# A change to a kernel

A Trainium2 kernel in raw Bass. Each change is traced through the code before it is run; then its result is given, and at the end why.

## The inputs

From the reference program:

~~~python
kernel_name = 'mk_sandwich_d1_jaxref_r4_17c95f'
~~~

The reference program's inputs, by name, type and shape:

~~~text
L0_attn_hidden_states: float32 [2, 2048, 256]
L0_attn_Wq: float32 [256, 256]
L0_attn_bq: float32 [256]
L0_attn_Wk: float32 [256, 256]
L0_attn_bk: float32 [256]
L0_attn_Wv: float32 [256, 256]
L0_attn_bv: float32 [256]
L0_attn_Wo: float32 [768, 256]
L0_attn_bo: float32 [256]
L0_attn_Wg: float32 [256, 3]
L0_attn_bg: float32 [3]
L0_attn_Wc: float32 [1024, 256]
L0_attn_bc: float32 [256]
L0_attn_Ws: float32 [256, 1]
L0_attn_bs: float32 [1]
L0_ffn_wqkv: float32 [2, 256, 1536]
L0_ffn_q_scale: float32 [2, 64]
L0_ffn_k_scale: float32 [2, 64]
L0_ffn_wo: float32 [2, 512, 256]
L0_ffn_ln_g: float32 [2, 256]
L0_ffn_ln_b: float32 [2, 256]
L0_ffn_w1: float32 [2, 256, 1364]
L0_ffn_b1: float32 [2, 1364]
L0_ffn_w2: float32 [2, 682, 256]
L0_ffn_b2: float32 [2, 256]
~~~

## The kernel

This version passes the check below. Parts that the changes do not touch are left out, as marked.

~~~python
from contextlib import ExitStack
import numpy as np
import concourse.bass as bass
from concourse import mybir
ALU = mybir.AluOpType
ACT = mybir.ActivationFunctionType
F32 = mybir.dt.float32
F32R = mybir.dt.float32r
AX_X = mybir.AxisListType.X
P = 128
B, N, D = 2, 2048, 256
DC = D // P
NB = B * N // P
BPB = N // P
GB = 4
NG = NB // GB
GPB = NG // B
GT = GB * P
RATIO, SEL, WIN = 4, 128, 64
# ... lines 20 to 25 stand in the diff
QK_SCALE = 8.0
HID = 682
FC = 6
FW = 114
BIG = 1e25
MARK = -3.4e38
# ... lines 32 to 35 left out
def hs_slot(t):
    return t + t // BPB
def build(nc, x0, Wq, bq, Wk, bk, Wv, bv, Wo, bo, Wg, bg, Wc, bc, Ws, bs,
          wqkv, q_scale, k_scale, wo, ln_g, ln_b, w1, b1, w2, b2, rope_base, out):
    with ExitStack() as ctx:
        base = [(nc.sbuf_base + 63) // 64 * 64]
        def place(name, shape, dt=F32):
            size = 4 * int(np.prod(shape[1:]))
            at = base[0]
            base[0] += (size + 31) // 32 * 32
            assert base[0] <= nc.sbuf_top, (name, base[0])
            return nc.alloc_sbuf_tensor_at(name, shape, dt, offset=at)
        def sem(name):
            return ctx.enter_context(nc.semaphore(name))
        x_sb = place("x_sb", [P, NB, D])
        hs_attn = place("hs_attn", [P, NB + B, P])
        hs_ffn = place("hs_ffn", [P, NB + B, P])
        ident = place("ident", [P, P])
# ... lines 54 to 56 left out
        neg_half = place("neg_half", [P, 16])
        warm = place("warm", [P, 1])
        raw = place("raw", [P, 3, 1536])
# ... lines 60 to 92 left out
        pT = place("pT", [P, 2, 4 * P])
        oT = place("oT", [P, INNER // P, P])
        base[0] = rope_at
# ... lines 96 to 99 left out
        base[0] = work_base
# ... lines 101 to 107 left out
        base[0] = wqkv_at
# ... lines 109 to 113 left out
        base[0] = stage0_base
        xnT = place("xnT", [P, DC, B * N])
        wq_sb = place("wq_sb", [P, DC, D])
        wk_sb = place("wk_sb", [P, DC, D])
        wv_sb = place("wv_sb", [P, DC, D])
        wc_sb = place("wc_sb", [P, RATIO * DC, D])
        wo3_sb = place("wo3_sb", [P, 3 * DC, D])
        wsg_sb = place("wsg_sb", [P, DC, 36])
        bsg_sb = place("bsg_sb", [P, 1])
        bqkc_sb = place("bqkc_sb", [P, 3, DC])
        bv_bc = place("bv_bc", [P, D])
        bo_bc = place("bo_bc", [P, D])
        rows = place("rows", [64, N])
        left = place("left", [64, N])
        place_row = place("place_row", [64, N])
        top8 = place("top8", [64, 8])
        iota1 = place("iota1", [P, P])
        turned = raw[:, 2, 0:BPB * 64].rearrange("p (c n) -> p c n", n=64)
# ... lines 132 to 137 stand in the diff
        x_in = place("x_in", [P, 2, GB, D])
        xn_st = place("xn_st", [P, GB, D])
# ... lines 140 to 161 stand in the diff
        kTc = place("kTc", [P, DC, NCOMP])
        vc = place("vc", [P, NCOMP // P, D])
        pc = place("pc", [P, NCOMP])
        pTc = place("pTc", [P, NCOMP // P, NCOMP])
# ... lines 166 to 171 stand in the diff
        phase_done = sem("phase_done")
        waited = sem("waited")
# ... lines 174 to 185 left out
            return type(n) is not int or 0 <= n - lag < NB
        def follows(b, n):
# ... lines 188 to 193 stand in the diff
            eng.drain().then_inc(phase_done, 1)
        def await_phase(eng, n):
# ... lines 196 to 200 left out
        w_loaded = sem("w_loaded")
# ... lines 202 to 204 left out
        l_stat_step = sem("l_stat_step")
        l_eps = sem("l_eps")
# ... lines 207 to 213 stand in the diff
        m_scaled = sem("m_scaled")
        m_norm = sem("m_norm")
        x1_made = sem("x1_made")
        x1_stats = sem("x1_stats")
        x1_aggr = sem("x1_aggr")
        x1_step = sem("x1_step")
        x1_root = sem("x1_root")
        x_made = sem("x_made")
# ... lines 222 to 226 left out
        x1_stored = sem("x1_stored")
        hs_moved = sem("hs_moved")
        row_t_ps = sem("row_t_ps")
# ... lines 230 to 251 stand in the diff
        pos_ps = sem("pos_ps")
        pos_ready = sem("pos_ready")
# ... lines 254 to 331 left out
        small_loaded = sem("small_loaded")
# ... lines 333 to 340 left out
        x0_b = x0.rearrange("b (t p) d -> (b t) p d", p=P)
        out_b = out.rearrange("b (t p) d -> (b t) p d", p=P)
        def group_of(dram, g):
            return dram[bass.ds(g * GB, GB), :, :].rearrange("t p d -> p t d")
        def col(v):
# ... lines 346 to 352 stand in the diff
        @block.sync
        def _(sp):
            def load_rope_operands(lay):
# ... lines 356 to 362 stand in the diff
                sp.sem_inc(started, 1)
            sp.wait_ge(rows_zero, 2)
# ... lines 365 to 369 left out
            for w_sb, w in ((wq_sb, Wq), (wk_sb, Wk), (wv_sb, Wv)):
                sp.dma_start(w_sb[:], w.rearrange("(c p) n -> p c n", p=P)).then_inc(w_loaded, 16)
            sp.dma_start(wo3_sb[:], Wo.rearrange("(c p) n -> p c n", p=P)).then_inc(w_loaded, 16)
# ... lines 373 to 378 stand in the diff
                for i in range(2):
                    sp.wait_ge(l_norm, u * (2 * GB) + (i + 1) * GB)
                    sp.dma_start(x_in[:, i], group_of(x0_b, u * 2 + 2 + i)).then_inc(x_loaded[i], 16)
            sp.dma_start(raw[:, 0:2], wqkv[0].rearrange("(c p) n -> p c n", p=P)).then_inc(raw_attn, 16)
            end_phase(sp, 1)
# ... lines 384 to 409 stand in the diff
            for lay in range(DEPTH):
                end_phase(sp, 4 + 4 * lay)
                sp.dma_start(wo_sb[:], wo[lay].rearrange("(c p) n -> p c n", p=P)).then_inc(wo_loaded, 16)
                sp.dma_start(ln_gb[:, 0], col(ln_g[lay])).then_inc(wo_loaded, 16)
                sp.dma_start(ln_gb[:, 1], col(ln_b[lay])).then_inc(wo_loaded, 16)
# ... lines 415 to 417 left out
                sp.dma_start(b2_sb[:], b2[lay].rearrange("(o n) -> o n", o=1).broadcast_to([P, D])).then_inc(wo_loaded, 16)
                sp.dma_start(raw[:, 0:2, 0:2 * HID], w1[lay].rearrange("(c p) n -> p c n", p=P)).then_inc(raw_ffn, 16)
                raw_w2 = raw[:, 2, :].rearrange("p (c n) -> p c n", n=D)
# ... lines 421 to 469 left out
        def _(pool):
# ... lines 471 to 502 left out
            def inverse_root(var, out_ap, eps, ready, n_ready, stepped, n_step, done, width):
                pool.wait_ge(ready, n_ready)
                settle(pool)
                pool.tensor_scalar(out_ap, var, eps, None, ALU.add).then_inc(stepped, 1)
                pool.wait_ge(stepped, n_step)
                settle(pool)
                pool.tensor_tensor(out_ap, out_ap, neg_half[:, 0:width], ALU.pow).then_inc(done, 1)
            with pool.Fori(0, NG // 2) as u:
                for i in range(2):
                    g = u * 2 + i
                    inverse_root(l_mv[:, i, :, 1], l_rstd[:, i], 1e-5, l_stats, (g + 1) * GB, l_eps, g + 1, l_rs, GB)
            end_phase(pool, 1)
            for b in range(B):
                pool.wait_ge(sel_used, (b + 1) * BPB)
# ... lines 517 to 551 stand in the diff
                settle(pool)
                pool.tensor_scalar(sc_x[:, 0, 0], qk_sc[:, 0], -QK_SCALE, None, ALU.mult).then_inc(sc_made, 1)
                pool.tensor_copy(sc_x[:, 0, 1], qk_sc[:, 1]).then_inc(sc_made, 1)
                for i, s in ((0, QK_SCALE), (1, -1.0)):
# ... lines 556 to 562 stand in the diff
                end_phase(pool, 4 + 4 * lay)
                k0 = lay * NB
                def stage_h(b):
# ... lines 566 to 569 left out
                    pool.tensor_copy(h_in[:, 0], x_sb[:, b, 0:P]).then_inc(h_staged, 1)
                    pool.tensor_copy(h_in[:, 1], hs_attn[:, b + b // BPB, :]).then_inc(h_staged, 1)
# ... lines 572 to 677 left out
        def _(act):
            act.wait_ge(consts_ready, 1)
            act.activation(warm[:], warm[:], ACT.Exp).then_inc(gate_exp, 1)
            for b in range(B):
                with act.Fori(0, GPB) as gg:
                    g = gg + b * GPB
                    for c in range(DC):
                        act.wait_ge(xnT_ps, 1 + 2 * g + c + 1)
                        settle(act)
                        act.activation(xnT[:, c, bass.ds(g * GT, GT)], bank[:, c], ACT.Copy).then_inc(xnT_ready, 1)
# ... lines 688 to 691 left out
                    act.activation(rows[32 * b:32 * b + 4, bass.ds(gg * GT, GT)], bank[32 * b:32 * b + 4, 2],
                                   ACT.Identity, bias=bsg_sb[32 * b:32 * b + 4, :]).then_inc(rows_ready, 1)
            end_phase(act, 1)
            act.wait_ge(row_t_ready, 1)
# ... lines 696 to 701 stand in the diff
                    if T == NCOMP:
                        act.activation(tokT[:, m, 0:T], bank[:, m, 0:T], ACT.Identity, bias=bqkc_sb[:, 2, m:m + 1]).then_inc(tok_ready, 1)
                    else:
                        act.activation(tokT[:, m, 0:T], bank[:, m, 0:T], ACT.Copy).then_inc(tok_ready, 1)
                for i, dst in enumerate((qTc, kTc)):
                    for m in range(DC):
                        act.wait_ge(com_qk_ps, 4 * job + 2 * i + m + 1)
                        act.activation(dst[:, m, 0:T], bank[:, 2 + 2 * i + m, 0:T], ACT.Identity, bias=bqkc_sb[:, i, m:m + 1]).then_inc(com_qk, 1)
                for qb in range(T // P):
                    act.wait_ge(com_nm, n0 + qb + 1)
                    act.activation(pc[:, 0:T], bank[:, 6, 0:T], ACT.Exp, bias=c_max[:, 1:2], scale=SCALE, accum_out=c_max[:, 2:3]).then_inc(com_e, 1)
                    act.wait_ge(com_pt_ps, n0 + qb + 1)
                    act.activation(pTc[:, 0:T // P, qb * P:(qb + 1) * P], bank[:, 7, 0:T].rearrange("p (k q) -> p k q", q=P), ACT.Copy).then_inc(com_pt, 1)
# ... lines 715 to 756 stand in the diff
                act.activation(wqkv_hi[:, c], raw[:, c], ACT.Copy).then_inc(split_hi, 1)
            for lay in range(DEPTH):
                act.wait_ge(x_made, NB)
                act.activation(kT[:, :, 1], zero[:, 0:1, None].broadcast_to([P, HEADS // 2, P]), ACT.Copy).then_inc(kv_zero, 1)
                act.activation(v_sb[:, 1], zero[:].broadcast_to([P, INNER]), ACT.Copy).then_inc(kv_zero, 1)
# ... lines 762 to 969 left out
        def _(pe):
            pe.wait_ge(consts_ready, 1)
            pe.wait_ge(w_small, 16 * 8)
            for b in range(B):
                with pe.Fori(0, GPB) as gg:
                    g = gg + b * GPB
                    pe.wait_ge(l_norm, (g + 1) * GB)
                    for c in range(DC):
                        if c == 0:
                            pe.wait_ge(xnT_ready, 1 + 2 * g)
                        for i in range(GB):
                            tr = pe.transpose(bank[:, c, i * P:(i + 1) * P], xn_st[:, i, c * P:(c + 1) * P], ident[:])
                        tr.then_inc(xnT_ps, 1)
                    pe.wait_ge(xnT_ready, 1 + 2 * g + 2)
                    pe.wait_ge(rows_ready, 1 + g)
                    for c in range(DC):
                        mm = pe.matmul(bank[0:36, 2], wsg_sb[:, c], xnT[:, c, bass.ds(g * GT, GT)],
                                       start=(c == 0), stop=(c == DC - 1))
                    mm.then_inc(rows_ps, 1)
            end_phase(pe, 1)
            for c in range(BPB):
# ... lines 991 to 996 stand in the diff
                    for m in range(DC):
                        for c in range(DC):
                            mm = pe.matmul(bank[:, 2 + 2 * i + m, 0:T], w_sb[:, c, m * P:(m + 1) * P], tokT[:, c, 0:T], start=(c == 0), stop=(c == DC - 1))
                        mm.then_inc(com_qk_ps, 1)
                for kb in range(T // P):
                    for c in range(DC):
                        mm = pe.matmul(bank[:, kb // 2, (kb % 2) * D:(kb % 2 + 1) * D], tokT[:, c, kb * P:(kb + 1) * P], wv_sb[:, c],
                                       start=(c == 0), stop=(c == DC - 1))
                mm.then_inc(com_v_ps, 1)
                pe.wait_ge(com_qk, 4 * (job + 1))
                for qb in range(T // P):
                    n = n0 + qb
                    pe.wait_ge(com_e, n)
                    for c in range(DC):
                        mm = pe.matmul(bank[:, 6, 0:T], qTc[:, c, qb * P:(qb + 1) * P], kTc[:, c, 0:T], start=(c == 0), stop=(c == DC - 1))
# ... lines 1012 to 1014 left out
                    for kb in range(T // P):
                        tr = pe.transpose(bank[:, 7, kb * P:(kb + 1) * P], pc[:, kb * P:(kb + 1) * P], ident[:])
# ... lines 1017 to 1023 left out
            for job, (T, b, at, n0) in enumerate(JOBS):
# ... lines 1025 to 1035 left out
                else:
                    if b == 0:
# ... lines 1038 to 1040 left out
                        for c in range(BPB):
                            tr = pe.transpose(bank[:, 6 + c // 8, (c % 8) * 64:(c % 8) * 64 + 64], place_row[:, c * P:(c + 1) * P], ident[0:64, 0:64])
                        tr.then_inc(pos_ps, 1)
                    for c in range(BPB):
                        n = b * BPB + c
                        pe.wait_ge(sel_made, n + 1)
                        for m in range(DC):
                            mm = pe.matmul(bank[:, m, 0:P], x_sb[:, n, m * P:(m + 1) * P], sel_m[:, n % 2], start=(c == 0), stop=(c == BPB - 1))
# ... lines 1049 to 1052 left out
                attend(job, T, at, n0)
            pe.wait_ge(com_c, len(JOBS))
            for n in range(B * (NCOMP // P)):
                b, qb = divmod(n, NCOMP // P)
                if n:
                    pe.wait_ge(com_add, n)
                terms = [(cT[:, m, n * P:(n + 1) * P], m) for m in range(DC)]
                if qb == 0:
                    at = B * NCOMP + b * P
                    terms += [(cT[:, m, at:at + P], DC + m) for m in range(DC)]
                for i, (c_ap, row) in enumerate(terms):
                    mm = pe.matmul(bank[:, 6, 0:D], c_ap, wo3_sb[:, row], start=(i == 0), stop=(i == len(terms) - 1))
# ... lines 1065 to 1113 stand in the diff
                k0 = lay * NB
                def transposes(b):
# ... lines 1116 to 1411 left out
        def _(dve):
# ... lines 1413 to 1466 left out
            for job, (T, b, at, n0) in enumerate(JOBS):
# ... lines 1468 to 1493 left out
                for qb in range(T // P):
# ... lines 1495 to 1501 left out
                    dve.tensor_scalar(c_max[:, 1:2], c_max[:, 0:1], -SCALE, None, ALU.mult).then_inc(com_nm, 1)
                    dve.wait_ge(com_e, n + 1)
                    dve.reciprocal(c_max[:, 3:4], c_max[:, 2:3]).then_inc(com_f, 1)
                    dve.wait_ge(com_f, 2 * n + 1)
                    which = 0 if T == NCOMP else 1
                    dve.tensor_tensor(c_max[:, 3:4], c_max[:, 3:4], gate[:, qb, b, which:which + 1], ALU.mult).then_inc(com_f, 1)
                    dve.wait_ge(com_f, 2 * n + 2)
                    dve.tensor_scalar(pc[:, 0:T], pc[:, 0:T], c_max[:, 3:4], None, ALU.mult).then_inc(com_p, 1)
            for n in range(B * (NCOMP // P)):
                b, qb = divmod(n, NCOMP // P)
                dve.wait_ge(com_o, n + 1)
                dve.wait_ge(bo_added, b + 1)
                dve.tensor_tensor(x_sb[:, b * BPB + qb], bank[:, 6, 0:D], x_sb[:, b * BPB + qb], ALU.add).then_inc(com_add, 1)
# ... lines 1515 to 1599 stand in the diff
                dve.wait_ge(split_hi, c + 1)
                dve.tensor_tensor(wqkv_lo[:, c], raw[:, c], wqkv_hi[:, c], ALU.subtract)
            for lay in range(DEPTH):
                dve.wait_ge(sc_made, 18 + 6 * (lay + 1))
                cs = raw[:, 2, 0:BPB * 64].rearrange("p (t k d) -> p t k d", t=BPB, k=2)
                for i in range(2):
# ... lines 1606 to 1612 stand in the diff
                k0 = lay * NB
                def lo(b):
# ... lines 1615 to 1622 left out
                    dve.tensor_tensor(hT_lo[:], bank[:, 3, 0:2 * P].rearrange("p (c t) -> p c t", c=DC), hT_hi[:], ALU.subtract).then_inc(hT_lo_ready, 1)
# ... lines 1624 to 1940 left out
    base = (half + 0.4 * DH).astype(np.float64) / (1.4 * DH)
    scale = base[None, :] ** (((t - N // 2) / 64.0).astype(np.float64))[:, None]
# ... lines 1943 to 1955 left out
    args.append(nc.dram_tensor("rope_base", arrays["rope_base"].shape, F32, kind="ExternalInput").ap())
# ... lines 1957 to 1960 left out
~~~

## The check

Each version is built for the chip and then run in the instruction-level simulator with its race detector on. The run must end, and the outputs must be finite and agree with the reference within bounds. A version can fail by a data race, a semaphore race, a deadlock, NaN or inf, wrong values, a read of memory that it has not written, or a refusal by the build. The simulator fills memory that was never written with NaN and refuses most reads of bytes that still belong to an earlier tile.

## Change 1, to the kernel above

~~~diff
--- before.py
+++ after.py
@@ -20,6 +20,8 @@
 NCOMP = N // RATIO
 SCALE = 0.25
 WK = WIN + WIN // 2
+UT = 4 * WIN + WIN // 2
+LATE = 2
 ROUNDS = SEL // 8
 DEPTH, HEADS, DH = 2, 8, 64
 INNER = HEADS * DH
@@ -132,6 +134,9 @@
         gate = place("gate", [P, BPB, B, 3])
         gsum = place("gsum", [P, BPB, B])
         mask_win = place("mask_win", [P, WK])
+        wp_sb = place("wp_sb", [P, DC, D])
+        bp_bc = raw[:, 2, BPB * 64:BPB * 64 + D]
+        bv_col = place("bv_col", [P, DC])
         after_const = base[0]
         base[0] = max(after_const, work_base)
         after_const = base[0]
@@ -140,22 +145,25 @@
         l_bst = place("l_bst", [P, 2, GB, 6])
         l_mv = place("l_mv", [P, 2, GB, 2])
         l_rstd = place("l_rstd", [P, 2, GB])
-        x0_in = x_in[:].rearrange("p a b d -> p (a b) d")
-        m_bst = place("m_bst", [P, 6])
-        m_mv = place("m_mv", [P, 2])
-        m_t = place("m_t", [P, 6])
-        m_scale = place("m_scale", [P, 1])
-        f_bst1 = place("f_bst1", [P, 6])
-        f_mv1 = place("f_mv1", [P, 2])
-        f_r = place("f_r", [P, 1])
-        xw = place("xw", [P, DC, WK])
-        qTw = place("qTw", [P, DC, 2, WIN])
-        kTw = place("kTw", [P, DC, WK])
-        vw = place("vw", [P, D])
-        pw = place("pw", [P, WK])
-        w_max = place("w_max", [P, 4])
-        pTw = place("pTw", [P, P])
-        cTw = place("cTw", [P, DC, P])
+        base[0] = after_const
+        x0_in = place("x0_in", [P, 4, GB, D])
+        hs_st = hs_ffn[:, 9:17, :].rearrange("p (a b) d -> p a b d", a=2)
+        xs_st = place("xs_st", [P, GB, D])
+        m_bst = place("m_bst", [P, 2, 6])
+        m_mv = place("m_mv", [P, 2, GB, 2])
+        m_t = place("m_t", [P, 2, GB])
+        m_scale = place("m_scale", [P, 2, GB])
+        m_shift = place("m_shift", [P, 2, GB])
+        f_bst1 = place("f_bst1", [P, 2, 6])
+        f_mv1 = place("f_mv1", [P, 2, GB, 2])
+        f_r = place("f_r", [P, 2, GB])
+        f_shift = place("f_shift", [P, 2, GB])
+        qTw = place("qTw", [P, 2, DC, 4, 2, WIN])
+        kTw = place("kTw", [P, 2, DC, UT])
+        vw = place("vw", [P, 2, D])
+        pw = place("pw", [P, 2, WK])
+        w_max = place("w_max", [P, 4, 4])
+        pTw = place("pTw", [P, 2, P])
         base[0] = after_const
         tokT = place("tokT", [P, DC, NCOMP])
         qTc = place("qTc", [P, DC, NCOMP])
@@ -166,6 +174,8 @@
         c_max = place("c_max", [P, 4])
         sel_m = place("sel_m", [P, 2, P])
         cT = place("cT", [P, DC, B * NCOMP + B * P])
+        wvT = cT[:, 0, 0:DC * D].rearrange("p (c m) -> p c m", c=DC)
+        bv_rep = cT[:, 1, 0:DC * P].rearrange("p (c m) -> p c m", c=DC)
         bank = ctx.enter_context(nc.psum_tensor("bank", [P, 8, 512], F32))
         x1_dram = nc.dram_tensor("x1_scratch", [NB, P, D], F32, kind="Internal").ap()
         consts_ready = sem("consts_ready")
@@ -188,6 +198,8 @@
             return type(b) is not int or b >= n
         def later(b, n):
             return min(b + n, NB - 1) if type(b) is int else b + n
+        def sin_operand(lay):
+            return pT[:] if lay else hs_ffn[:, 1:9, :].rearrange("p (a s) n -> p a (s n)", a=2)
         def settle(eng):
             eng.sem_inc(waited, 1)
         def arrive(eng):
@@ -207,7 +219,7 @@
         l_rs = sem("l_rs")
         l_norm = sem("l_norm")
         l_copied = sem("l_copied")
-        x0_loaded = sem("x0_loaded")
+        x0_loaded = [sem(f"x0_loaded{i}") for i in range(4)]
         m_stats = sem("m_stats")
         m_aggr = sem("m_aggr")
         m_step = sem("m_step")
@@ -230,22 +242,19 @@
         row_t_ready = sem("row_t_ready")
         gate_step = sem("gate_step")
         gate_exp = sem("gate_exp")
-        win_x = sem("win_x")
-        win_q_ps = sem("win_q_ps")
-        win_k_ps = sem("win_k_ps")
+        wp_ps = sem("wp_ps")
+        wp_ready = sem("wp_ready")
+        win_qk_ps = sem("win_qk_ps")
+        win_qk = sem("win_qk")
         win_v_ps = sem("win_v_ps")
-        win_q = sem("win_q")
-        win_k = sem("win_k")
         win_v = sem("win_v")
         win_s = sem("win_s")
         win_m = sem("win_m")
         win_e = sem("win_e")
         win_f = sem("win_f")
-        win_p = sem("win_p")
+        shift_made = sem("shift_made")
         win_pt_ps = sem("win_pt_ps")
         win_pt = sem("win_pt")
-        win_c_ps = sem("win_c_ps")
-        win_c = sem("win_c")
         win_o = sem("win_o")
         win_add = sem("win_add")
         topk_step = sem("topk_step")
@@ -346,7 +355,7 @@
             return v.rearrange("(c p) -> p c", p=P)
         def row_bc(v):
             return v.rearrange("(o n) -> o n", o=1).broadcast_to([P, v.shape[0]])
-        NLOAD = 10
+        NLOAD = 11
         JOBS = [(NCOMP, 0, 0, 0), (NCOMP, 1, NCOMP, 4), (P, 0, B * NCOMP, 8), (P, 1, B * NCOMP + P, 9)]
         ctx.enter_context(nc.allow_non_contiguous_dma(reason="biases and scales, a few hundred elements"))
         block = ctx.enter_context(nc.Block())
@@ -356,7 +365,7 @@
                 sp.dma_start(qk_sc[:, 0], q_scale[lay].rearrange("(o n) -> o n", o=1).broadcast_to([P, DH])).then_inc(small_loaded, 16)
                 sp.dma_start(qk_sc[:, 1], k_scale[lay].rearrange("(o n) -> o n", o=1).broadcast_to([P, DH])).then_inc(small_loaded, 16)
                 sp.dma_start(raw[:, 2, 0:BPB * 64], rope_base[:, 0]).then_inc(small_loaded, 16)
-                sp.dma_start(pT[:].rearrange("p a n -> p (a n)"), rope_base[:, 1]).then_inc(small_loaded, 16)
+                sp.dma_start(sin_operand(lay).rearrange("p a n -> p (a n)"), rope_base[:, 1]).then_inc(small_loaded, 16)
             for g in range(2):
                 sp.dma_start(x_in[:, g], group_of(x0_b, g)).then_inc(x_loaded[g], 16)
             for started in (l_copied, v_ready, win_add, x_attn, x_ffn, xnT_ps, xnT_ready, rows_ready, nT_ps, nT_lo, *out_stored):
@@ -373,6 +382,7 @@
             sp.dma_start(wc_sb[:], Wc.rearrange("(c p) n -> p c n", p=P)).then_inc(w_loaded, 16)
             for i, v in enumerate((bq, bk, bc)):
                 sp.dma_start(bqkc_sb[:, i], col(v)).then_inc(w_loaded, 16)
+            sp.dma_start(bv_col[:], col(bv)).then_inc(w_loaded, 16)
             sp.dma_start(bv_bc[:], row_bc(bv)).then_inc(w_loaded, 16)
             sp.dma_start(bo_bc[:], row_bc(bo)).then_inc(w_loaded, 16)
             with sp.Fori(0, NG // 2 - 1) as u:
@@ -384,26 +394,27 @@
             end_phase(sp, 2)
             arrive(sp)
             load_rope_operands(0)
-            sp.dma_start(x_in[:, 0], group_of(x0_b, 0)).then_inc(x0_loaded, 16)
-            sp.wait_ge(x0_loaded, 16)
-            sp.dma_start(x_in[:, 1], group_of(x0_b, 1)).then_inc(x0_loaded, 16)
-            def move_group(g, i):
-                sp.wait_ge(x_made, (g + 1) * GB)
-                sp.dma_start(hs_attn[1:P, bass.ds(g * GB + g // GPB, GB), :],
-                             x_sb[0:P - 1, bass.ds(g * GB, GB), P:D]).then_inc(hs_moved, 16)
-                sp.dma_start(hs_attn[0:1, bass.ds(g * GB + g // GPB + 1, GB), :],
-                             x_sb[P - 1:P, bass.ds(g * GB, GB), P:D]).then_inc(hs_moved, 16)
-                sp.dma_start(group_of(x1_dram, g), x_in[:, i]).then_inc(x1_stored, 16)
-            with sp.Fori(0, NG // 2 - 1) as u:
-                for i in range(2):
-                    g = u * 2 + i
-                    move_group(g, i)
-                    sp.wait_ge(x1_stored, 16 * (g + 1))
-                    sp.wait_ge(x0_loaded, 16 * (g + 2))
-                    sp.dma_start(x_in[:, i], group_of(x0_b, g + 2)).then_inc(x0_loaded, 16)
-            move_group(NG - 2, 0)
-            sp.wait_ge(x1_stored, 16 * (NG - 1))
-            move_group(NG - 1, 1)
+            for g in range(4):
+                sp.dma_start(x0_in[:, g], group_of(x0_b, g)).then_inc(x0_loaded[g], 16)
+            def store_x1(g):
+                sp.wait_ge(x1_made, g + 1)
+                sp.dma_start(group_of(x1_dram, g), x0_in[:, g % 4]).then_inc(x1_stored, 16)
+            def move_group(g):
+                sp.wait_ge(shift_made, g + 1)
+                at = g * GB + g // GPB
+                sp.dma_start(hs_attn[1:P, at:at + GB, :], hs_st[0:P - 1, g % 2]).then_inc(hs_moved, 16)
+                sp.dma_start(hs_attn[0:1, at + 1:at + 1 + GB, :], hs_st[P - 1:P, g % 2]).then_inc(hs_moved, 16)
+            def next_x0(g):
+                sp.wait_ge(x_made, (g - 3) * GB)
+                sp.wait_ge(x1_stored, 16 * (g - 1))
+                sp.dma_start(x0_in[:, g % 4], group_of(x0_b, g)).then_inc(x0_loaded[g % 4], 16)
+            for g in range(NG + 2):
+                if g < NG:
+                    store_x1(g)
+                if g >= 2:
+                    if g + 2 < NG:
+                        next_x0(g + 2)
+                    move_group(g - 2)
             sp.wait_ge(x1_stored, 16 * NG)
             sp.wait_ge(hs_moved, 32 * NG)
             await_phase(sp, 3)
@@ -517,35 +528,50 @@
                 pool.tensor_tensor(x_sb[:, b * BPB:(b + 1) * BPB, :], x_sb[:, b * BPB:(b + 1) * BPB, :],
                                    bo_bc[:, None, :].broadcast_to([P, BPB, D]), ALU.add).then_inc(bo_added, 1)
             end_phase(pool, 2)
-            def double_norm_scale(b):
-                pool.wait_ge(m_aggr, b + 1)
-                settle(pool)
-                var = m_mv[:, 1:2]
-                pool.tensor_scalar(m_t[:, 0:1], var, 0.25, 1e-6, ALU.mult, ALU.add).then_inc(m_step, 1)
-                pool.tensor_scalar(m_t[:, 1:2], var, 0.25, None, ALU.mult).then_inc(m_step, 1)
-                pool.wait_ge(m_step, 7 * b + 2)
-                pool.tensor_tensor(m_t[:, 0:1], m_t[:, 0:1], neg_half[:, 0:1], ALU.pow).then_inc(m_step, 1)
-                pool.wait_ge(m_step, 7 * b + 3)
-                pool.tensor_tensor(m_t[:, 2:3], m_t[:, 1:2], m_t[:, 0:1], ALU.mult).then_inc(m_step, 1)
-                pool.wait_ge(m_step, 7 * b + 4)
-                pool.tensor_tensor(m_t[:, 3:4], m_t[:, 2:3], m_t[:, 0:1], ALU.mult).then_inc(m_step, 1)
-                pool.wait_ge(m_step, 7 * b + 5)
-                settle(pool)
-                pool.tensor_scalar(m_t[:, 4:5], m_t[:, 3:4], 1e-5, 4.0, ALU.add, ALU.mult).then_inc(m_step, 1)
-                pool.wait_ge(m_step, 7 * b + 6)
-                pool.tensor_tensor(m_t[:, 5:6], m_t[:, 4:5], neg_half[:, 0:1], ALU.pow).then_inc(m_step, 1)
-                pool.wait_ge(m_step, 7 * b + 7)
-                pool.tensor_tensor(m_scale[:], m_t[:, 5:6], m_t[:, 0:1], ALU.mult).then_inc(m_scaled, 1)
-            def x1_norm_root(b):
-                inverse_root(f_mv1[:, 1:2], f_r[:], 1e-5, x1_aggr, b + 1, x1_step, b + 1, x1_root, 1)
-            double_norm_scale(0)
-            double_norm_scale(1)
-            with pool.Fori(0, NB - 2) as b:
-                x1_norm_root(b)
-                double_norm_scale(b + 2)
+            def sum_scales(g):
+                i = g % 2
+                pool.wait_ge(m_aggr, GB * (g + 1))
+                if g >= 2:
+                    pool.wait_ge(m_norm, GB * (g - 1))
+                var = m_mv[:, i, :, 1]
+                pool.tensor_scalar(m_t[:, 0], var, 1.0 + 1e-5, 4e-11, ALU.mult, ALU.add).then_inc(m_step, 1)
+                pool.wait_ge(m_step, 3 * g + 1)
+                pool.tensor_tensor(m_scale[:, i], m_t[:, 0], neg_half[:, 0:GB], ALU.pow).then_inc(m_step, 1)
+                pool.wait_ge(m_step, 3 * g + 2)
+                pool.tensor_tensor(m_t[:, 1], m_mv[:, i, :, 0], m_scale[:, i], ALU.mult).then_inc(m_step, 1)
+                pool.wait_ge(m_step, 3 * g + 3)
+                pool.tensor_scalar(m_shift[:, i], m_t[:, 1], -1.0, None, ALU.mult).then_inc(m_scaled, 1)
+            def make_x1(g):
+                pool.wait_ge(m_norm, GB * (g + 1))
+                pool.wait_ge(x0_loaded[g % 4], 16 * (g // 4 + 1))
+                pool.tensor_tensor(x0_in[:, g % 4], x0_in[:, g % 4], xs_st[:], ALU.add).then_inc(x1_made, 1)
+            def x1_scales(g):
+                i = g % 2
+                pool.wait_ge(x1_aggr, GB * (g + 1))
+                if g >= 2:
+                    pool.wait_ge(x_made, GB * (g - 1))
+                pool.tensor_scalar(f_r[:, i], f_mv1[:, i, :, 1], 1e-5, None, ALU.add).then_inc(x1_step, 1)
+                pool.wait_ge(x1_step, 3 * g + 1)
+                pool.tensor_tensor(f_r[:, i], f_r[:, i], neg_half[:, 0:GB], ALU.pow).then_inc(x1_step, 1)
+                pool.wait_ge(x1_step, 3 * g + 2)
+                pool.tensor_tensor(f_shift[:, i], f_mv1[:, i, :, 0], f_r[:, i], ALU.mult).then_inc(x1_step, 1)
+                pool.wait_ge(x1_step, 3 * g + 3)
+                pool.tensor_scalar(f_shift[:, i], f_shift[:, i], -1.0, None, ALU.mult).then_inc(x1_root, 1)
+            def shifted(g):
+                pool.wait_ge(x_made, GB * (g + 1))
+                if g:
+                    pool.wait_ge(hs_moved, 32 * g)
+                pool.tensor_copy(hs_st[:, g % 2], x_sb[:, g * GB:(g + 1) * GB, P:D]).then_inc(shift_made, 1)
+            for G in range(1, NG + 5):
+                if 0 <= G - 2 < NG - LATE:
+                    make_x1(G - 2)
+                if G - 1 < NG:
+                    sum_scales(G - 1)
+                if 0 <= G - 3 < NG:
+                    x1_scales(G - 3)
+                if 0 <= G - 4 < NG:
+                    shifted(G - 4)
             arrive(pool)
-            x1_norm_root(NB - 2)
-            x1_norm_root(NB - 1)
             await_phase(pool, 3)
             for lay in range(DEPTH):
                 pool.wait_ge(small_loaded, 64 * (lay + 1))
@@ -556,7 +582,7 @@
                     pool.tensor_scalar(sc_x[:, 1, i, 0:32], qk_sc[:, i, 32:64], s, None, ALU.mult).then_inc(sc_made, 1)
                     pool.tensor_scalar(sc_x[:, 1, i, 32:64], qk_sc[:, i, 0:32], -s, None, ALU.mult).then_inc(sc_made, 1)
                 pool.wait_ge(sc_made, 18 + 6 * (lay + 1))
-                sn = pT[:].rearrange("p a (t k d) -> p (a t) k d", k=2, d=32)
+                sn = sin_operand(lay).rearrange("p a (t k d) -> p (a t) k d", k=2, d=32)
                 for i, h in ((0, 0), (0, 1), (1, 0)):
                     pool.tensor_tensor(rope[:, :, 1, i, 32 * h:32 * h + 32], sn[:, :, i, :],
                                        sc_x[:, 1, i, 32 * h:32 * h + 32][:, None, :].broadcast_to([P, BPB, 32]), ALU.mult)
@@ -696,6 +722,12 @@
             act.activation(gate[:, :, 0], turned[:, :, 1:4], ACT.Exp, scale=-1.0).then_inc(gate_exp, 1)
             act.activation(gate[:, :, 1], turned[:, :, 33:36], ACT.Exp, scale=-1.0).then_inc(gate_exp, 1)
             act.wait_ge(w_loaded, 16 * NLOAD)
+            act.activation(bv_rep[:], bv_col[:, :, None].broadcast_to([P, DC, P]), ACT.Copy).then_inc(wp_ready, 1)
+            act.wait_ge(wp_ps, 1)
+            act.activation(wvT[:], bank[:, 2].rearrange("p (c m) -> p c m", c=DC), ACT.Copy).then_inc(wp_ready, 1)
+            act.wait_ge(wp_ps, 2)
+            act.activation(wp_sb[:], bank[:, 3].rearrange("p (c n) -> p c n", c=DC), ACT.Copy).then_inc(wp_ready, 1)
+            act.activation(bp_bc[:], bank[:, 4, 0:D], ACT.Copy).then_inc(wp_ready, 1)
             for job, (T, b, at, n0) in enumerate(JOBS):
                 act.wait_ge(tok_ps, job + 1)
                 for m in range(DC):
@@ -715,42 +747,59 @@
                 act.wait_ge(com_c_ps, job + 1)
                 act.activation(cT[:, :, at:at + T], bank[:, 0:2, 0:T], ACT.Copy).then_inc(com_c, 1)
             end_phase(act, 2)
-            def token(j):
-                return (j % NB) // BPB * N + (j % BPB) * WIN
-            def win_front(j):
-                if type(j) is not int or j:
-                    act.wait_ge(win_v_ps, j)
-                settle(act)
-                act.activation(xw[:], xnT[:, :, bass.ds(token(j), WK)], ACT.Copy).then_inc(win_x, 1)
-            def win_qk(j):
-                act.wait_ge(win_q_ps, j + 1)
-                if type(j) is not int or j:
-                    act.wait_ge(win_s, j)
-                for m in range(DC):
-                    for w in range(2):
-                        act.activation(qTw[:, m, w, :], bank[:, 0, m * WK + w * WIN // 2:m * WK + w * WIN // 2 + WIN],
-                                       ACT.Identity, bias=bqkc_sb[:, 0, m:m + 1]).then_inc(win_q, 1)
-                act.wait_ge(win_k_ps, j + 1)
-                for m in range(DC):
-                    act.activation(kTw[:, m], bank[:, 1, m * WK:(m + 1) * WK],
-                                   ACT.Identity, bias=bqkc_sb[:, 1, m:m + 1]).then_inc(win_k, 1)
+            def unit_out(k):
+                h, u = divmod(k, 4)
+                m = u % DC
+                act.wait_ge(win_qk_ps, k + 1)
+                if h >= 2:
+                    act.wait_ge(win_s, 4 * (h - 1))
+                if u < DC:
+                    act.activation(qTw[:, h % 2, m, :, 0, :], bank[:, k % 2, 0:4 * WIN].rearrange("p (j t) -> p j t", t=WIN),
+                                   ACT.Identity, bias=bqkc_sb[:, 0, m:m + 1])
+                    act.activation(qTw[:, h % 2, m, :, 1, :], bank[:, k % 2, WIN // 2:UT].rearrange("p (j t) -> p j t", t=WIN),
+                                   ACT.Identity, bias=bqkc_sb[:, 0, m:m + 1]).then_inc(win_qk, 1)
+                else:
+                    act.activation(kTw[:, h % 2, m], bank[:, k % 2, 0:UT], ACT.Identity, bias=bqkc_sb[:, 1, m:m + 1]).then_inc(win_qk, 1)
             def win_exp(j):
                 act.wait_ge(win_m, j + 1)
-                act.activation(pw[:], pw[:], ACT.Exp, bias=w_max[:, 0:1], scale=-1.0,
-                               accum_out=w_max[:, 2:3]).then_inc(win_e, 1)
-            win_qk(0)
-            win_front(0)
+                act.activation(pw[:, j % 2], pw[:, j % 2], ACT.Exp, bias=w_max[:, j % 4, 0:1], scale=-1.0,
+                               accum_out=w_max[:, j % 4, 2:3]).then_inc(win_e, 1)
+            def win_turned(j):
+                act.wait_ge(win_pt_ps, j + 1)
+                if j >= 2:
+                    act.wait_ge(win_o, j - 1)
+                act.activation(pTw[0:WK, j % 2], bank[0:WK, 4, 0:P], ACT.Copy).then_inc(win_pt, 1)
+            def norm_sum(b):
+                g, r = divmod(b, GB)
+                act.wait_ge(m_scaled, g + 1)
+                if g:
+                    act.wait_ge(x1_made, g)
+                act.activation(xs_st[:, r], x_sb[:, b, :], ACT.Identity, bias=m_shift[:, g % 2, r:r + 1],
+                               scale=m_scale[:, g % 2, r:r + 1]).then_inc(m_norm, 1)
+            def norm_x1(b):
+                g, r = divmod(b, GB)
+                act.wait_ge(x1_root, g + 1)
+                act.activation(x_sb[:, b, :], x0_in[:, g % 4, r], ACT.Identity, bias=f_shift[:, g % 2, r:r + 1],
+                               scale=f_r[:, g % 2, r:r + 1]).then_inc(x_made, 1)
+            for k in range(5):
+                unit_out(k)
             win_exp(0)
-            win_qk(1)
-            win_front(1)
-            with act.Fori(0, NB) as j:
-                act.wait_ge(win_pt_ps, j + 1)
-                act.activation(pTw[0:WK, :], bank[0:WK, 4, 0:P], ACT.Copy).then_inc(win_pt, 1)
-                act.wait_ge(win_c_ps, j + 1)
-                act.activation(cTw[:], bank[:, 5, 0:2 * P].rearrange("p (m q) -> p m q", m=DC), ACT.Copy).then_inc(win_c, 1)
-                win_exp(j + 1)
-                win_front(j + 2)
-                win_qk(j + 2)
+            for n in range(NB + 18):
+                g, r = divmod(n, GB)
+                if n + 1 < NB:
+                    win_exp(n + 1)
+                if n < NB:
+                    win_turned(n)
+                if n + 5 < NB:
+                    unit_out(n + 5)
+                if r >= 2 and 0 <= n - 6 < NB:
+                    b = (n - 6) // GB * GB + 2 * (r - 2)
+                    norm_sum(b)
+                    norm_sum(b + 1)
+                if r < 2 and 0 <= n - 16 < NB:
+                    b = (n - 16) // GB * GB + 2 * r
+                    norm_x1(b)
+                    norm_x1(b + 1)
             end_phase(act, 3)
             act.wait_ge(raw_attn, 16)
             for c in range(DC):
@@ -991,6 +1040,18 @@
                 tr = pe.transpose(bank[:, 6 + c // 8, (c % 8) * 64:(c % 8) * 64 + 64], rows[:, c * P:(c + 1) * P], ident[0:64, 0:64])
             tr.then_inc(row_t_ps, 1)
             pe.wait_ge(w_loaded, 16 * NLOAD)
+            for c in range(DC):
+                for m in range(DC):
+                    tr = pe.transpose(bank[:, 2, (c * DC + m) * P:(c * DC + m + 1) * P], wv_sb[:, m, c * P:(c + 1) * P], ident[:])
+            tr.then_inc(wp_ps, 1)
+            pe.wait_ge(wp_ready, 2)
+            for m in range(DC):
+                for c in range(DC):
+                    pe.matmul(bank[:, 3, m * D:(m + 1) * D], wvT[:, c, m * P:(m + 1) * P], wo3_sb[:, 2 * DC + c], start=(c == 0), stop=(c == DC - 1))
+            for c in range(DC):
+                mm = pe.matmul(bank[:, 4, 0:D], bv_rep[:, c], wo3_sb[:, 2 * DC + c], start=(c == 0), stop=(c == DC - 1))
+            mm.then_inc(wp_ps, 1)
+            pe.wait_ge(wp_ready, 4)
             def attend(job, T, at, n0):
                 pe.wait_ge(tok_ready, 2 * (job + 1))
                 for i, w_sb in enumerate((wq_sb, wk_sb)):
@@ -1065,49 +1126,56 @@
                 mm.then_inc(com_o, 1)
             end_phase(pe, 2)
             def token(j):
-                return (j % NB) // BPB * N + (j % BPB) * WIN
-            def win_qk(j):
-                for i, w_sb in enumerate((wq_sb, wk_sb)):
-                    for m in range(DC):
-                        for c in range(DC):
-                            mm = pe.matmul(bank[:, i, m * WK:(m + 1) * WK], w_sb[:, c, m * P:(m + 1) * P], xnT[:, c, bass.ds(token(j), WK)],
-                                           start=(c == 0), stop=(c == DC - 1))
-                    mm.then_inc((win_q_ps, win_k_ps)[i], 1)
-            def win_values(j, c):
-                if c == 0:
-                    pe.wait_ge(win_x, j + 1)
-                    if type(j) is not int or j:
-                        pe.wait_ge(win_v, j)
-                mm = pe.matmul(bank[0:WK, 2, 0:D], xw[:, c], wv_sb[:, c], start=(c == 0), stop=(c == DC - 1))
-                if c == DC - 1:
-                    mm.then_inc(win_v_ps, 1)
+                return j // BPB * N + j % BPB * WIN
+            def unit(k):
+                h, u = divmod(k, 4)
+                m = u % DC
+                w_sb = (wq_sb, wk_sb)[u // DC]
+                if k >= 2:
+                    pe.wait_ge(win_qk, k - 1)
+                for c in range(DC):
+                    mm = pe.matmul(bank[:, k % 2, 0:UT], w_sb[:, c, m * P:(m + 1) * P], xnT[:, c, token(4 * h):token(4 * h) + UT],
+                                   start=(c == 0), stop=(c == DC - 1))
+                mm.then_inc(win_qk_ps, 1)
+            def win_values(j):
+                if j >= 2:
+                    pe.wait_ge(win_v, j - 1)
+                for c in range(DC):
+                    mm = pe.matmul(bank[0:WK, 2 + j % 2, 0:D], xnT[:, c, token(j):token(j) + WK], wp_sb[:, c], start=(c == 0), stop=(c == DC - 1))
+                mm.then_inc(win_v_ps, 1)
             def win_scores(j):
-                pe.wait_ge(win_q, 4 * j + 4)
-                pe.wait_ge(win_k, 2 * j + 2)
+                pe.wait_ge(win_qk, 4 * (j // 4) + 4)
+                if j:
+                    pe.wait_ge(win_m, j)
+                i, s = j // 4 % 2, j % 4
                 for m in range(DC):
-                    mm = pe.matmul(bank[:, 3, 0:WK], qTw[:, m].rearrange("p a b -> p (a b)"), kTw[:, m], start=(m == 0), stop=(m == DC - 1))
+                    mm = pe.matmul(bank[:, 5, 0:WK], qTw[:, i, m, s].rearrange("p a b -> p (a b)"), kTw[:, i, m, s * WIN:s * WIN + WK],
+                                   start=(m == 0), stop=(m == DC - 1))
                 mm.then_inc(win_s, 1)
-            win_qk(0)
-            win_values(0, 0)
-            win_values(0, 1)
+            def win_turn(j):
+                pe.wait_ge(win_e, j + 1)
+                if j:
+                    pe.wait_ge(win_pt, j)
+                pe.transpose(bank[0:WK, 4, 0:P], pw[:, j % 2], ident[:]).then_inc(win_pt_ps, 1)
+            def win_out(j):
+                pe.wait_ge(win_pt, j + 1)
+                pe.wait_ge(win_v, j + 1)
+                if j >= 2:
+                    pe.wait_ge(win_add, 1 + j - 1)
+                pe.matmul(bank[:, 6 + j % 2, 0:D], pTw[0:WK, j % 2], vw[0:WK, j % 2], start=True, stop=True).then_inc(win_o, 1)
+            for k in range(5):
+                unit(k)
+            win_values(0)
             win_scores(0)
-            win_qk(1)
-            with pe.Fori(0, NB) as j:
-                pe.wait_ge(win_p, j + 1)
-                pe.transpose(bank[0:WK, 4, 0:P], pw[:], ident[:]).then_inc(win_pt_ps, 1)
-                win_values(j + 1, 0)
-                pe.wait_ge(win_pt, j + 1)
-                for m in range(DC):
-                    mm = pe.matmul(bank[:, 5, m * P:(m + 1) * P], vw[0:WK, m * P:(m + 1) * P], pTw[0:WK, :], start=True, stop=True)
-                mm.then_inc(win_c_ps, 1)
-                win_values(j + 1, 1)
-                win_scores(j + 1)
-                win_qk(j + 2)
-                pe.wait_ge(win_c, j + 1)
-                pe.wait_ge(win_add, 1 + j)
-                for m in range(DC):
-                    mm = pe.matmul(bank[:, 6, 0:D], cTw[:, m], wo3_sb[:, 2 * DC + m], start=(m == 0), stop=(m == DC - 1))
-                mm.then_inc(win_o, 1)
+            for n in range(NB):
+                if n + 1 < NB:
+                    win_scores(n + 1)
+                if n + 5 < NB:
+                    unit(n + 5)
+                win_turn(n)
+                if n + 1 < NB:
+                    win_values(n + 1)
+                win_out(n)
             end_phase(pe, 3)
             for lay in range(DEPTH):
                 end_phase(pe, 4 + 4 * lay)
@@ -1515,85 +1583,68 @@
             end_phase(dve, 2)
             def win_values(j):
                 dve.wait_ge(win_v_ps, j + 1)
-                if type(j) is not int or j:
-                    dve.wait_ge(win_c_ps, j)
-                dve.tensor_tensor(vw[0:WK, :], bank[0:WK, 2, 0:D], bv_bc[0:WK, :], ALU.add).then_inc(win_v, 1)
+                if j >= 2:
+                    dve.wait_ge(win_o, j - 1)
+                dve.tensor_tensor(vw[0:WK, j % 2], bank[0:WK, 2 + j % 2, 0:D], bp_bc[0:WK, :], ALU.add).then_inc(win_v, 1)
             def win_hide(j):
                 dve.wait_ge(win_s, j + 1)
-                if type(j) is not int or j:
-                    dve.wait_ge(win_pt_ps, j)
-                settle(dve)
-                dve.tensor_tensor_reduce(pw[:], bank[:, 3, 0:WK], mask_win[:], -SCALE, 3e38, ALU.add, ALU.min, w_max[:, 0:1]).then_inc(win_m, 1)
+                if j >= 2:
+                    dve.wait_ge(win_pt_ps, j - 1)
+                dve.tensor_tensor_reduce(pw[:, j % 2], bank[:, 5, 0:WK], mask_win[:], -SCALE, 3e38, ALU.add, ALU.min, w_max[:, j % 4, 0:1]).then_inc(win_m, 1)
             def win_inverse(j):
                 dve.wait_ge(win_e, j + 1)
-                dve.reciprocal(w_max[:, 3:4], w_max[:, 2:3]).then_inc(win_f, 1)
-            def win_weigh(j):
-                dve.wait_ge(win_f, j + 1)
-                dve.tensor_scalar(pw[:], pw[:], w_max[:, 3:4], gate[:, j % BPB, (j % NB) // BPB, 2:3], ALU.mult, ALU.mult).then_inc(win_p, 1)
+                dve.reciprocal(w_max[:, j % 4, 3:4], w_max[:, j % 4, 2:3]).then_inc(win_f, 1)
+            def win_gate(j):
+                dve.wait_ge(win_f, 2 * j + 1)
+                dve.tensor_tensor(w_max[:, j % 4, 1:2], w_max[:, j % 4, 3:4], gate[:, j % BPB, j // BPB, 2:3], ALU.mult).then_inc(win_f, 1)
             def win_add_up(j):
                 dve.wait_ge(win_o, j + 1)
-                dve.tensor_tensor(x_sb[:, j, :], bank[:, 6, 0:D], x_sb[:, j, :], ALU.add).then_inc(win_add, 1)
+                dve.wait_ge(win_f, 2 * j + 2)
+                dve.scalar_tensor_tensor(x_sb[:, j, :], bank[:, 6 + j % 2, 0:D], w_max[:, j % 4, 1:2], x_sb[:, j, :], ALU.mult, ALU.add).then_inc(win_add, 1)
             def sum_stats(b):
                 dve.wait_ge(win_add, 1 + b + 1)
-                settle(dve)
-                dve.bn_stats(m_bst[:], x_sb[:, b, :]).then_inc(m_stats, 1)
+                dve.bn_stats(m_bst[:, b % 2], x_sb[:, b, :]).then_inc(m_stats, 1)
             def sum_moments(b):
                 dve.wait_ge(m_stats, b + 1)
-                settle(dve)
-                dve.bn_aggr(m_mv[:], m_bst[:]).then_inc(m_aggr, 1)
-            def norm_sum(b):
-                dve.wait_ge(m_scaled, b + 1)
-                dve.tensor_scalar(xn_st[:, 0], x_sb[:, b, :], m_mv[:, 0:1], m_scale[:], ALU.subtract, ALU.mult).then_inc(m_norm, 1)
-            def make_x1(b):
-                dve.wait_ge(m_norm, b + 1)
-                dve.wait_ge(x0_loaded, 16 * (b // GB + 1))
-                dve.tensor_tensor(x0_in[:, b % (2 * GB), :], x0_in[:, b % (2 * GB), :], xn_st[:, 0], ALU.add).then_inc(x1_made, 1)
+                if b >= 2 * GB:
+                    dve.wait_ge(m_scaled, b // GB - 1)
+                dve.bn_aggr(m_mv[:, b // GB % 2, b % GB], m_bst[:, b % 2]).then_inc(m_aggr, 1)
+            def make_x1(g):
+                dve.wait_ge(m_norm, GB * (g + 1))
+                dve.wait_ge(x0_loaded[g % 4], 16 * (g // 4 + 1))
+                dve.tensor_tensor(x0_in[:, g % 4], x0_in[:, g % 4], xs_st[:], ALU.add).then_inc(x1_made, 1)
             def x1_moments(b):
-                dve.wait_ge(x1_made, b + 1)
-                settle(dve)
-                dve.bn_stats(f_bst1[:], x0_in[:, b % (2 * GB), :]).then_inc(x1_stats, 1)
+                dve.wait_ge(x1_made, b // GB + 1)
+                dve.bn_stats(f_bst1[:, b % 2], x0_in[:, b // GB % 4, b % GB]).then_inc(x1_stats, 1)
             def x1_aggregate(b):
                 dve.wait_ge(x1_stats, b + 1)
-                settle(dve)
-                dve.bn_aggr(f_mv1[:], f_bst1[:]).then_inc(x1_aggr, 1)
-            def norm_x1(b):
-                dve.wait_ge(x1_root, b + 1)
-                dve.tensor_scalar(x_sb[:, b, :], x0_in[:, b % (2 * GB), :], f_mv1[:, 0:1], f_r[:], ALU.subtract, ALU.mult).then_inc(x_made, 1)
-            def window_step(j, before):
-                win_values(j + 1)
-                win_hide(j + 1)
-                if before >= 2:
-                    x1_moments(j - 2)
-                win_inverse(j + 1)
-                if before >= 2:
-                    x1_aggregate(j - 2)
-                win_weigh(j + 1)
-                win_add_up(j)
-                if before >= 1:
-                    norm_sum(j - 1)
-                sum_stats(j)
-                if before >= 1:
-                    make_x1(j - 1)
-                sum_moments(j)
-                if before >= 2:
-                    norm_x1(j - 2)
+                if b >= 2 * GB:
+                    dve.wait_ge(x1_root, b // GB - 1)
+                dve.bn_aggr(f_mv1[:, b // GB % 2, b % GB], f_bst1[:, b % 2]).then_inc(x1_aggr, 1)
             win_values(0)
             win_hide(0)
-            win_inverse(0)
-            win_weigh(0)
-            window_step(0, 0)
-            window_step(1, 1)
-            with dve.Fori(2, NB) as j:
-                window_step(j, 2)
+            for n in range(NB + 18):
+                if n + 1 < NB:
+                    win_hide(n + 1)
+                if n % GB == 0 and NG - LATE <= n // GB - 2 < NG:
+                    make_x1(n // GB - 2)
+                if 1 <= n <= NB:
+                    win_add_up(n - 1)
+                if n < NB:
+                    win_inverse(n)
+                if 9 <= n < NB + 9:
+                    x1_moments(n - 9)
+                if 1 <= n <= NB:
+                    sum_stats(n - 1)
+                if n < NB:
+                    win_gate(n)
+                if n + 1 < NB:
+                    win_values(n + 1)
+                if 9 <= n < NB + 9:
+                    x1_aggregate(n - 9)
+                if 1 <= n <= NB:
+                    sum_moments(n - 1)
             arrive(dve)
-            x1_moments(NB - 2)
-            x1_aggregate(NB - 2)
-            norm_sum(NB - 1)
-            make_x1(NB - 1)
-            norm_x1(NB - 2)
-            x1_moments(NB - 1)
-            x1_aggregate(NB - 1)
-            norm_x1(NB - 1)
             dve.wait_ge(x_made, NB)
             await_phase(dve, 3)
             for c in range(DC):
@@ -1606,7 +1657,7 @@
                     for h in range(2):
                         dve.tensor_tensor(rope[:, :, 0, i, 32 * h:32 * h + 32], cs[:, :, i, :],
                                           sc_x[:, 0, i, 32 * h:32 * h + 32][:, None, :].broadcast_to([P, BPB, 32]), ALU.mult)
-                sn = pT[:].rearrange("p a (t k d) -> p (a t) k d", k=2, d=32)
+                sn = sin_operand(lay).rearrange("p a (t k d) -> p (a t) k d", k=2, d=32)
                 dve.tensor_tensor(rope[:, :, 1, 1, 32:64], sn[:, :, 1, :],
                                   sc_x[:, 1, 1, 32:64][:, None, :].broadcast_to([P, BPB, 32]), ALU.mult)
                 end_phase(dve, 4 + 4 * lay)
~~~

### Trace

1. Hunks in order.
- Constants `UT` = 288 and `LATE` = 2.
- `wp_sb`, `bv_col`, and `bp_bc` in `raw[:, 2, 1024:1280]`.
- The window work area is laid out again: four-slot `x0_in`, `hs_st` in `hs_ffn` slots 9..16, `xs_st`, and doubled statistics and window tiles.
- `wvT`, `bv_rep` lie inside `cT`. `sin_operand(0)` is `hs_ffn` slots 1..8.
- `x0_loaded` becomes four semaphores. New: `wp_*`, `win_qk*`, `shift_made`.
- `NLOAD` = 11.
- SP: store, shift and reload loop. Pool: group scales, `make_x1`, shifts. ACT: Wp setup, unit evacuation, both normalizations. PE: Wp, units, a direct `win_out` (banks 0-1, 2-3, 4, 5, 6-7). DVE: unrolled window and moments.

2. `NLOAD`: five weights, bq, bk, bc, `bv_col`, bv and bo make 5+3+1+2 = 11. The count matches.

3. Are the Wp operands right? The transpose puts Wv[mP+p, cP+n] at `wvT[n, c, mP+p]`. The product over c with `wo3_sb[:, 2*DC + c]` gives rows m of Wv·Wo3 in bank 3, 2·256 = 512 columns, one bank. The m=0 group finishes before m=1 starts, so clearing the has_written bits loses no partial sum. `bv_rep` gives bv·Wo3 on every partition. `wp_ready` counts `bv_rep` 1, `wvT` 2, `wp_sb` 3, `bp_bc` 4; PE waits for 2, then 4, before the jobs reuse banks 2 to 4. `cT` gets its real contents only after `com_c_ps`, after those reads.

4. Is the algebra kept? The old row was gate·softmax·(v+bv)·Wo3. The new one is unnormalized exp times (xn·Wp+bp), scaled per query by gate/sum in `scalar_tensor_tensor`. Queries are the partitions of `bank[:, 6 + j % 2]`, so a `[P, 1]` scalar fits, with one PSUM and one SBUF tensor input. The double-norm scale squared was 1/(4·(t3+1e-5)(v/4+1e-6)), whose denominator expands to v(1+1e-5)+4e-11, the constants now written. Equal.

5. Units: h = 7 starts at token 2048+768 and reads 288 columns, within 4096. The second query view `WIN // 2:UT` has 256 columns. Keys `s*64 + 96` reach 288 at s=3. Unit k reuses bank k%2 after `win_qk` ≥ k-1, which is unit k-2 evacuated. `qTw`/`kTw` slot h%2 is rewritten after `win_s` ≥ 4(h-1), the last score of h-2.

6. Do window slots close? `pw`: hide(j) waits `win_pt_ps` j-1, turn(j-2). `pTw` and `vw`: `win_o` j-1. Bank 2+j%2: `win_v` j-1. Bank 5: `win_m` j. Bank 4: `win_pt` j. Bank 6+j%2: `win_add` ≥ j, and with its initial 1 that is add_up(j-2). `win_f` rises by inverse then gate: 2j+1, 2j+2. `w_max` has four slots, and column 1 is read one trip later. All are covered.

7. Can the window stall? PE at n=3 scores j=4, needing 8 evacuated units: 0..4 initially plus 5, 6, 7 at n=0..2, and ACT emits unit 7 at n=2. At n=7, 12 are needed and unit 11 came at n=6. ACT unit 8 waits `win_s` 4, given at PE n=2. PE out(31) waits `win_add` 31, from DVE n=30. It moves.

8. ACT groups: `norm_sum` takes b=0,1 at n=6, 2,3 at n=7, and 30,31 at n=35. `norm_x1` takes 0,1 at n=16 and 30,31 at n=45, inside range 50. `m_scaled` g+1 needs DVE n=4g+4, before ACT n=4g+6. x1_moments(4g) at DVE n=4g+9 needs `make_x1(g)`, fed by ACT n=4g+7, whose own needs from DVE end at n=4g+7. No cycle there.

9. Could Pool block? At G=g+1 it does make(g-1), sum_scales(g), x1_scales(g-2), shifted(g-3). The last needs ACT n=4g+5, before make(g) at G=g+2. `make_x1(4)` needs reload 4 at SP trip 2, which waits `x_made` 4 and `x1_stored` 48; both follow from Pool G≤4. shifted(5) at G=9 needs move 4 after store(6), and DVE supplies `x1_made` 7 at n=32 from `m_norm` 28 (ACT n=31). shifted(6) needs store(7), from DVE n=36 and ACT n=35. Both proceed.

10. `x1_made` has two producers. Can DVE's seventh increment precede Pool's sixth? ACT `norm_sum(24)` waits `x1_made` ≥ 6, and DVE needs `m_norm` 28. This also protects the single `xs_st`.

11. DMA counts. The Trainium skill's DMA page warns that two in-flight DMAs sharing a semaphore can fill an intermediate count. `next_x0(g)` waits 16(g-1) on `x1_stored` when exactly g-1 stores have been issued, so the wait is for all. `hs_moved` 32g likewise follows g issued pairs. `x0_loaded` is one per slot. The slot's earlier engine readers end by `x_made` ≥ 4(g-3).

12. Statistics reuse: `m_mv` waits `m_scaled`, `f_mv1` waits `x1_root`, `m_scale` waits `m_norm` 4(g-1), `f_r` waits `x_made` 4(g-1). `m_step` and `x1_step` advance three per group, and the waits 3g+1..3g+3 agree.

13. Borrowed places. Rope loads touch `raw[:, 2, 0:1024]`; `bp_bc` starts at 1024. Slots 1..8 and 9..16 of `hs_ffn` are disjoint and skip slots 0 and 17, the batch starts. `at` for g=7 is 29, so the second move ends at slot 33, within 34.

14. Space. The window area is 20480+416+8192+4608+2048+768+64+1024 = 37600 bytes; the compressed area is 16384+2048+8192+32+1024+10240 = 37920, still the larger. Constants grow by 2048+32. Printed tiles before the stage come to 86624, stage constants to 83744; with 37920 the sum is 208288 against roughly 212992, if the stage starts straight after `raw`. Lines 54-56, 60-92 and the bases are left out, so the total stays open.

15. Does anything overwrite `x0_in` during the last store? SP arrives early and waits `x1_stored` for the last store only before its await of phase 3; that wait does not hold ACT at phase 3. ACT writes `wqkv_hi`, then `kT` and `v_sb` after `x_made`. Queue order behind move 6 does not by itself prove that store(7) finished: Pool's wait for `hs_moved` 224 proves it only on the SDMA engines where move 6 posts its increment. The stage area starts at `max(after_const, work_base)`, but the addresses of `kT` and `v_sb` are left out. Slot 3 lies 12 to 16 KiB into the area, where the old `x_in` did not reach. This stays unproven.

16. Weighing: every printed count, slot and bank closes. The riskiest new access is store(7) reading `x0_in` slot 3 against early layer-0 writes; `sp.wait_ge(x1_stored, 16 * NG)` protects whatever follows SP's later phase 4, and the rest depends on unseen addresses and on that order behind move 6. Space is the second doubt. For the reused slots `sp.wait_ge(x1_stored, 16 * (g - 1))` closes the reload. The forecast is a pass.

Verdict before the run: it passes the check (chance of passing: 70 in 100).

### Result

The version passed the check.

## Why change 1 passed

A near version failed with a semaphore race:

~~~text
SemaphoreRace: Pool (I-833) waits for semaphore $134 hs_moved >= 32, which can be met by SP (I-256) (incremented it to 16), SP (I-257) (incremented it to 32) and also by SP (I-264) (incremented it to 48), SP (I-265) (incremented it to 64): on hardware the wait may pass after either.
~~~

From that version to this one:

~~~diff
--- before.py
+++ after.py
@@ -560,6 +560,6 @@
             def shifted(g):
                 pool.wait_ge(x_made, GB * (g + 1))
-                if g >= 2:
-                    pool.wait_ge(hs_moved, 32 * (g - 1))
+                if g:
+                    pool.wait_ge(hs_moved, 32 * g)
                 pool.tensor_copy(hs_st[:, g % 2], x_sb[:, g * GB:(g + 1) * GB, P:D]).then_inc(shift_made, 1)
             for G in range(1, NG + 5):
~~~

The easiest place to break was the two-slot `hs_st` with its one semaphore `hs_moved`. Each move issues two DMAs, 32 in all. `shifted(g)` now runs `pool.wait_ge(hs_moved, 32 * g)` before its copy. At that point `shift_made` is g, so SP, held by `sp.wait_ge(shift_made, g + 1)`, has issued at most moves 0 to g-1. Their full total is exactly 32g, so only all of them can meet the wait.

The near version waited for `32 * (g - 1)` from g = 2. `shifted(1)` had no wait on `hs_moved`, so `shift_made` could reach 2 and both moves could be in flight when `shifted(2)` waited for 32. The message names that: `hs_moved >= 32` can be met by the pair that brings it to 16 and 32 (likely move 0), or with the pair at 48 and 64 (likely move 1). The copy into slot 0 could then overtake move 0's read.

The deciding rule comes from the message; the DMA page of the Trainium skill supports it: increments of two DMAs in flight on one semaphore can fill a count before the earlier one has landed. The chip itself: not run.

The trace in hindsight. The forecast was right. Step 11 decided it: `hs_moved` 32g follows exactly g issued pairs, and the `x1_stored` wait of 16(g-1) follows exactly g-1 stores. It cites the page's warning that applies, though it spends one clause on `hs_moved` and does not derive the bound from `shift_made`. Step 9 checks the stricter wait against a stall where the moves sit behind the last two stores: `shifted(5)` needs move 4, `shifted(6)` needs move 5, and both come. The pass settles the space doubt of step 14 for the build, and shows that no conflict over `x0_in` slot 3 (step 15) was reported. Both doubts rested on left-out lines; for the chip, step 15 is not run.

To carry over. When a copy into a double-buffered staging tile is gated by a DMA semaphore shared by successive moves, check that at each wait the count equals the full total of every move that can have been issued by then, or that the increments of any further move are ordered after those the wait counts; otherwise a wait one move behind is ambiguous.
